# A change to a kernel

A Trainium2 kernel in raw Bass. Each change is traced through the code before it is run; then its result is given, and at the end why.

## The inputs

From the reference program:

~~~python
kernel_name = 'mk_conv_seq_d1_conv_nhwc192_r2_188ace'
~~~

The reference program's inputs, by name, type and shape:

~~~text
x: float32 [8, 64, 64, 96]
L0_conv_u_w: float32 [288, 96]
L0_conv_u_b: float32 [288]
L0_conv_v_w: float32 [288, 96]
L0_conv_v_b: float32 [288]
L0_conv_o_w: float32 [96, 288]
L0_conv_o_b: float32 [96]
L0_conv_rpe1_pos_w: float32 [256, 1]
L0_conv_rpe1_pos_b: float32 [256]
L0_conv_rpe1_lw: float32 [3, 256, 256]
L0_conv_rpe1_lb: float32 [3, 256]
L0_conv_rpe1_out_w: float32 [288, 256]
L0_conv_rpe1_out_b: float32 [288]
L0_conv_rpe2_pos_w: float32 [256, 1]
L0_conv_rpe2_pos_b: float32 [256]
L0_conv_rpe2_lw: float32 [3, 256, 256]
L0_conv_rpe2_lb: float32 [3, 256]
L0_conv_rpe2_out_w: float32 [288, 256]
L0_conv_rpe2_out_b: float32 [288]
~~~

## The kernel

This version passes the check below. Parts that the changes do not touch are left out, as marked.

~~~python
import concourse.bass as bass
from concourse import mybir
from contextlib import ExitStack
IMAGES, HEIGHT, WIDTH, E = 8, 64, 64, 96
D = 288
RPE, LAYERS = 256, 3
EPS = 1e-8
TINY = 1e-30
P = 128
NB = 4
STEPS = HEIGHT // 2
HALVES = IMAGES // NB
ALL_STEPS = HALVES * STEPS
KE = E + 1
NCH = D // E
GROUP = 32
GROUPS = D // GROUP
UNIT = 8
GU = GROUP // UNIT
UNITS = D // UNIT
HALF_UNITS = 2 * UNITS
RC = RPE // P
TOK = NB * P
STATS = 8
SPC = ALL_STEPS // STATS
CH = 4
LAG_V, LAG_O = 2, 3
def tno_kernel(nc, x, u_wT, u_b, v_wT, v_b, o_wT, o_b, pos_w, pos_b, lwT, lb, out_wT, out_b, out):
    f32, f32r, i32 = mybir.dt.float32, mybir.dt.float32r, mybir.dt.int32
    ALU, ACT, AX = mybir.AluOpType, mybir.ActivationFunctionType, mybir.AxisListType
    ctx = ExitStack()
    with ctx:
        base = -(-nc.sbuf_base // 32) * 32
        def place(name, shape, offset, dtype=f32):
            return nc.alloc_sbuf_tensor_at(name, shape, dtype, offset=base + offset)
        V_BYTES = STEPS * D * NB * 4
        v = place("v", [P, STEPS, D, NB], 0)
        x_all = place("x_all", [P, STATS, SPC * NB, E], 0)
        x_sq = place("x_sq", [P, 2, SPC * NB, E], STATS * SPC * NB * E * 4)
        late = (STATS + 2) * SPC * NB * E * 4
        w_raw = place("w_raw", [KE, 2, D], late)
        n_ss = place("n_ss", [P, ALL_STEPS * NB], late + 2304)
        n_root = place("n_root", [P, ALL_STEPS * NB], late + 3328)
        n_inv = place("n_inv", [P, ALL_STEPS * NB], late + 4352)
        n_new = place("n_new", [P, ALL_STEPS * NB], late + 5376)
        HB = STEPS * GROUP * NB * 4
        vh = place("vh", [P, 2, STEPS, GROUP, NB], V_BYTES)
        toep = place("toep", [P, GU, UNIT, P], V_BYTES + 2 * HB)
        stage = place("stage", [P, 2, 64 * UNIT], V_BYTES + 2 * HB + 16384)
        region_end = V_BYTES + 2 * HB + 16384 + 4096
# ... lines 51 to 53 left out
        xn_b = place("xn_b", [P, 2, NB, E], V_BYTES + 27648)
        xh = place("xh", [KE, 2, TOK], V_BYTES + 32768, f32r)
        xl = place("xl", [KE, 2, TOK], V_BYTES + 36864, f32r)
        x_a = place("x_a", [P, 2, NB, E], V_BYTES + 40960)
        x_b = place("x_b", [P, CH, NB, E], V_BYTES + 44032)
        r_lw = place("r_lw", [P, 2, LAYERS, RC, RPE], V_BYTES)
        r_ow = place("r_ow", [P, 2, RC, D], V_BYTES + 12288)
        r_pos = place("r_pos", [P, P], V_BYTES + 16896)
        r_ones = place("r_ones", [P, P], V_BYTES + 17408)
# ... lines 63 to 75 left out
        wo = place("wo", [KE, NCH, P], region_end + 4608)
        ident = place("ident", [P, P], region_end + 6144)
        rn = place("rn", [P, ALL_STEPS * NB], region_end + 6656)
        assert base + region_end + 7680 <= nc.sbuf_usable_end
        ps = ctx.enter_context(nc.psum_tensor("ps", [P, 8, 512], f32))
        V_BANK = [0, 2]
        U_BANK = [0, 1, 2]
        Y_BANK = [4, 5, 3]
        X_BANK, O_BANK = 6, 7
        v_dram = nc.dram_tensor("v_dram", (HALVES, STEPS, P, D * NB), f32, kind="Internal").ap()
        y_dram = nc.dram_tensor("y_dram", (HALVES, STEPS, P, D * NB), f32, kind="Internal").ap()
        a_dram = nc.dram_tensor("a_dram", (2, UNITS, P, UNIT), f32, kind="Internal").ap()
        def by_column(dram, half):
            return dram[half].rearrange("t (q k w) m -> k (t q) w m", q=2, k=2)
        def sem(name):
            return ctx.enter_context(nc.semaphore(name))
        x_all_loaded = [sem(f"x_all_loaded{k}") for k in range(STATS)]
        weights_loaded, rpe_loaded = sem("weights_loaded"), sem("rpe_loaded")
        zeroed, consts_ready, positions = sem("zeroed"), sem("consts_ready"), sem("positions")
        squared, norms_summed, norms_rooted = sem("squared"), sem("norms_summed"), sem("norms_rooted")
        dve_chain = sem("dve_chain")
        rpe_squared, rpe_summed, rpe_rooted = sem("rpe_squared"), sem("rpe_summed"), sem("rpe_rooted")
        rpe_normed, rpe_layer = sem("rpe_normed"), sem("rpe_layer")
        a_ready, a_stored = sem("a_ready"), sem("a_stored")
        xa_loaded = [sem(f"xa_loaded{k}") for k in range(2)]
        xb_loaded = [sem(f"xb_loaded{k}") for k in range(CH)]
        x_scaled, x_transposed, xh_ready, xl_ready = (
            sem("x_scaled"), sem("x_transposed"), sem("xh_ready"), sem("xl_ready"))
# ... lines 104 to 116 left out
        def wait(engine, semaphore, count):
            if isinstance(count, int) and count <= 0:
                return
            engine.wait_ge(semaphore, count)
        def xs_a(half, t):
            return t if half == 0 else STEPS + 1 + 2 * t
        def xs_b(half, t):
            return STEPS + 2 * t if half == 0 else 3 * STEPS + t
        def chunks(engine, body):
            body(0, True)
            with engine.Fori(1, STEPS // CH) as c:
                body(c, False)
        def groups(engine, row_block, column_block):
            row_block(0, 0)
            with engine.Fori(0, (GROUPS - 1) // 2) as i:
                for k in range(2):
                    row_block(2 * i + (k + 1), GU + 2 * GU * (2 * i + k))
                    column_block(2 * i + k, k, 2 * GU + 2 * GU * (2 * i + k))
            column_block(GROUPS - 1, (GROUPS - 1) % 2, GU + 2 * GU * (GROUPS - 1))
        block = ctx.enter_context(nc.Block())
        @block.sync
        def _(sp):
# ... lines 139 to 142 left out
            sp.dma_start(r_pw[:, 0], pos_w).then_inc(rpe_loaded, 16)
            sp.dma_start(r_pw[:, 1], pos_b).then_inc(rpe_loaded, 16)
            sp.dma_start(r_lb[:], lb).then_inc(rpe_loaded, 16)
            for k in range(STATS):
                sp.dma_start(x_all[:, k].rearrange("p (s n) e -> p s (n e)", s=SPC),
                             x[SPC * k:SPC * (k + 1)].rearrange("s p m -> p s m")).then_inc(x_all_loaded[k], 16)
            for n, (w, b) in enumerate(((v_wT, v_b), (u_wT, u_b))):
                sp.dma_start(w_raw[0:E, n], w).then_inc(weights_loaded, 16)
                sp.dma_start(w_raw[E:KE, n], b).then_inc(weights_loaded, 16)
            sp.wait_ge(zeroed, 3)
            sp.dma_start(wo[0:E, :, 0:E], o_wT.rearrange("(k c) e -> c k e", c=E)).then_inc(weights_loaded, 16)
            sp.dma_start(wo[E:KE, 0, 0:E], o_b).then_inc(weights_loaded, 16)
            sp.wait_ge(a_ready, 2)
            for n in range(2):
                sp.dma_start(a_dram[n].rearrange("u k c -> k u c"),
                             r_a[:, n].rearrange("p (u c) -> p u c", c=UNIT)).then_inc(a_stored, 16)
            def load_a(half, t, r):
                wait(sp, x_transposed, xs_a(half, t) - (1 if half == 0 else 3))
                sp.dma_start(x_a[:, r % 2].rearrange("p n e -> p (n e)"),
                             x[bass.ds(STEPS * half + t, 1)].rearrange("s p m -> p (s m)")).then_inc(xa_loaded[r % 2], 16)
            def store_v(half, t):
                sp.wait_ge(v_ready, 2 * (STEPS * half + t) + 2)
                sp.dma_start(v_dram[half, bass.ds(t, 1)].rearrange("s p m -> p (s m)"),
                             v[:, bass.ds(t, 1)].rearrange("p s c n -> p (s c n)")).then_inc(v_stored, 16)
            def load_b(half, t, r, first):
                if half or not first:
# ... lines 169 to 174 left out
            def store_out(half, t, r):
                sp.wait_ge(o_ready, STEPS * half + t + 1)
                sp.dma_start(out[bass.ds(STEPS * half + t, 1)].rearrange("s p m -> p (s m)"),
                             x_b[:, r].rearrange("p n e -> p (n e)")).then_inc(o_stored[r], 16)
            def phase_a(c, first):
                for r in range(CH):
                    load_a(0, CH * c + r, r)
                    if not first or r >= LAG_V:
                        store_v(0, CH * c + (r - LAG_V))
            chunks(sp, phase_a)
            for t in range(STEPS - LAG_V, STEPS):
                store_v(0, t)
            def phase_c(half):
                sp.wait_ge(a_stored, 32)
                for k in range(CH if half else 0):
# ... lines 190 to 197 left out
                def load_vh(group, slot):
                    for k in range(2):
                        sp.dma_start(vh[64 * k:64 * k + 64, slot].rearrange("p w c n -> p w (c n)"),
                                     by_column(v_dram, half)[k][:, :, bass.ds(group * (GROUP * NB), GROUP * NB)]
                                     ).then_inc(vh_loaded[slot], 16)
                def store_yh(group, slot, n):
                    sp.wait_ge(conv_out, HALF_UNITS * half + n)
                    for k in range(2):
                        sp.dma_start(by_column(y_dram, half)[k][:, :, bass.ds(group * (GROUP * NB), GROUP * NB)],
                                     vh[64 * k:64 * k + 64, slot].rearrange("p w c n -> p w (c n)")
                                     ).then_inc(yh_stored, 16)
                def toeps(axis, group, n):
                    for u in range(GU):
                        load_toep(axis, group * GU + u, u, n + u)
# ... lines 212 to 214 left out
                toeps(0, 1, GU)
                load_vh(1, 1)
                toeps(1, 0, 2 * GU)
                done = 2 * GROUPS * 16 * half
                def later(group, slot):
                    n = GU + 2 * GU * (group - 1)
                    toeps(0, group, n)
                    store_yh(group - 2, slot, n)
                    toeps(1, group - 1, n + GU)
                    sp.wait_ge(yh_stored, done + 32 * (group - 1))
                    load_vh(group, slot)
                later(2, 0)
                with sp.Fori(0, (GROUPS - 3) // 2) as i:
                    for k in range(2):
                        later(2 * i + (3 + k), (3 + k) % 2)
                toeps(1, GROUPS - 1, GU + 2 * GU * (GROUPS - 1))
                store_yh(GROUPS - 2, (GROUPS - 2) % 2, GU + 2 * GU * (GROUPS - 1))
                store_yh(GROUPS - 1, (GROUPS - 1) % 2, HALF_UNITS)
                sp.wait_ge(yh_stored, done + 32 * GROUPS)
            def phase_b(half, with_a):
                def body(c, first):
                    for r in range(CH):
                        t = CH * c + r
                        load_b(half, t, r, first)
                        if with_a:
                            load_a(1, t, r)
                            if not first or r >= LAG_V:
                                store_v(1, CH * c + (r - LAG_V))
                        if not first or r >= LAG_O:
                            store_out(half, CH * c + (r - LAG_O), (r - LAG_O) % CH)
# ... lines 245 to 257 left out
        def _(pool):
# ... lines 259 to 262 left out
            nc.gpsimd.affine_select(out=ident[:], in_=ident[:], compare_op=ALU.not_equal, fill=1.0, base=0,
                                    pattern=[[-1, P]], channel_multiplier=1).then_inc(consts_ready, 1)
            nc.gpsimd.iota(r_posi[:], pattern=[[-1, P]], base=WIDTH - 1, channel_multiplier=0).then_inc(positions, 1)
            pool.wait_ge(positions, 1)
            nc.gpsimd.tensor_copy(r_pos[:], r_posi[:]).then_inc(positions, 1)
            def scale(half, t, source, target, loaded, count):
                pool.wait_ge(loaded, count)
                factor = rn[:, bass.ds((STEPS * half + t) * NB, NB)].unsqueeze(2).to_broadcast([P, NB, E])
                nc.gpsimd.tensor_tensor(out=target, in0=source, in1=factor, op=ALU.mult).then_inc(x_scaled, 1)
            def scale_a(half, t, c, r):
                scale(half, t, x_a[:, r % 2], x_a[:, r % 2], xa_loaded[r % 2],
                      16 * (STEPS // 2) * half + 32 * c + (16 * (r // 2) + 16))
            def scale_b(half, t, c, r):
                back = xs_b(half, t) - (3 if half == 0 else 1)
                if not (isinstance(t, int) and t < 2):
                    pool.wait_ge(x_transposed, back)
                scale(half, t, x_b[:, r], xn_b[:, r % 2], xb_loaded[r], 16 * (STEPS // CH) * half + 16 * c + 16)
            pool.wait_ge(norms_rooted, 2)
            def phase_a(c, first):
                for r in range(CH):
                    scale_a(0, CH * c + r, c, r)
            chunks(pool, phase_a)
            def phase_b(half, with_a):
                def body(c, first):
                    for r in range(CH):
                        t = CH * c + r
                        scale_b(half, t, c, r)
                        pool.wait_ge(ysum_loaded[r % 2], 16 * (STEPS // 2) * half + 32 * c + (16 * (r // 2) + 16))
                        nc.gpsimd.tensor_tensor(out=ysum[:, r % 2].rearrange("p c n -> p (c n)"),
                                                in0=ysum[:, r % 2].rearrange("p c n -> p (c n)"),
                                                in1=v[:, bass.ds(t, 1)].rearrange("p s c n -> p (s c n)"),
                                                op=ALU.add).then_inc(ysum_ready, 1)
                        if with_a:
                            scale_a(1, t, c, r)
                chunks(pool, body)
            phase_b(0, True)
            phase_b(1, False)
        @block.scalar
        def _(act):
            for layer in range(LAYERS + 1):
                act.wait_ge(rpe_summed, layer + 1)
                nc.scalar.activation(r_root[:], ps[:, 0, 0:2 * P].rearrange("p (n k) -> p n k", n=2), ACT.Sqrt,
                                     scale=1.0 / RPE).then_inc(rpe_rooted, 1)
                for k in range(2 * layer, 2 * layer + 2):
                    act.wait_ge(x_all_loaded[k], 16)
                    wait(act, norms_summed, k - 1)
                    nc.scalar.activation(x_sq[:, k % 2], x_all[:, k], ACT.Square).then_inc(squared, 1)
            act.wait_ge(norms_summed, STATS)
            nc.scalar.activation(n_root[:], n_ss[:], ACT.Sqrt, scale=1.0 / E).then_inc(norms_rooted, 1)
            def high(xs, r):
                act.wait_ge(x_transposed, xs + 1)
                wait(act, x_projected, xs - 1)
                nc.scalar.copy(xh[0:E, r % 2], ps[0:E, X_BANK]).then_inc(xh_ready, 1)
            def silu_v(half, t, xs):
                for q in range(2):
                    if q == 0:
                        act.wait_ge(v_first, STEPS * half + t + 1)
                        if half:
                            act.wait_ge(ysum_ready, t + 1)
                    else:
                        act.wait_ge(x_projected, xs + 1)
                    nc.scalar.activation(
                        v[:, bass.ds(t, 1), :, 2 * q:2 * q + 2].rearrange("p s c n -> p (s c) n"),
                        ps[:, V_BANK[q]:V_BANK[q] + 2, 0:D].rearrange("p n c -> p c n"),
                        ACT.Silu).then_inc(v_ready, 1)
            def silu_u(half, t, xs):
                for k in range(NCH):
                    if k < NCH - 1:
                        act.wait_ge(u_part, (NCH - 1) * (STEPS * half + t) + (k + 1))
                    else:
                        act.wait_ge(x_projected, xs + 1)
                    wait(act, g_ready, NCH * (STEPS * half + t) - (NCH - 1 - k))
                    nc.scalar.activation(ut[:, k], ps[0:E, U_BANK[k]], ACT.Silu).then_inc(u_ready, 1)
            def phase_a(c, first):
                for r in range(CH):
                    t = CH * c + r
                    high(xs_a(0, t), r)
                    silu_v(0, t, xs_a(0, t))
            chunks(act, phase_a)
            def phase_c(half):
                def evacuate(n, u, target):
                    act.wait_ge(conv_done, HALF_UNITS * half + n + 1)
                    nc.scalar.copy(target, ps[:, 2 * u:2 * u + 2].rearrange(
                        "p k (c t n) -> p t (k c) n", c=NB, t=STEPS)).then_inc(conv_out, 1)
                def rows(group, n):
                    for u in range(GU):
                        evacuate(n + u, u, v[:, :, bass.ds(group * GROUP + u * UNIT, UNIT), :])
                def columns(group, slot, n):
                    for u in range(GU):
                        evacuate(n + u, u, vh[:, slot, :, u * UNIT:(u + 1) * UNIT, :])
                groups(act, rows, columns)
            def phase_b(half, with_a):
                def body(c, first):
                    for r in range(CH):
                        t = CH * c + r
                        high(xs_b(half, t), 0 if with_a else r)
                        silu_u(half, t, xs_b(half, t))
                        if with_a:
                            high(xs_a(1, t), 1)
                            silu_v(1, t, xs_a(1, t))
                chunks(act, body)
            phase_c(0)
            phase_b(0, True)
            phase_c(1)
            phase_b(1, False)
        @block.vector
        def _(dve):
            links = [0]
            def link(instruction):
                links[0] += 1
                instruction.then_inc(dve_chain, 1)
                dve.wait_ge(dve_chain, links[0])
            def inverse(target, root, inv, new, total, scale):
                link(nc.vector.tensor_scalar_max(root, root, TINY))
                link(nc.vector.reciprocal(inv, root))
                link(nc.vector.scalar_tensor_tensor(out=new, in0=total, scalar=scale, in1=inv,
                                                    op0=ALU.mult, op1=ALU.mult))
                link(nc.vector.tensor_tensor(out=new, in0=new, in1=root, op=ALU.add))
                link(nc.vector.tensor_scalar(new, new, 0.5, EPS, ALU.mult, ALU.add))
                return nc.vector.reciprocal(target, new)
            def sum_squares(k):
                dve.wait_ge(squared, k + 1)
                nc.vector.reduce_sum(n_ss[:, SPC * NB * k:SPC * NB * (k + 1)], x_sq[:, k % 2],
                                     axis=AX.X).then_inc(norms_summed, 1)
            dve.wait_ge(rpe_loaded, 9 * 16)
            dve.wait_ge(positions, 2)
            for n in range(2):
                for c in range(RC):
                    last = nc.vector.tensor_scalar(r_h[:, n, c], r_pos[:], r_pw[:, 0, n, c:c + 1],
                                                   r_pw[:, 1, n, c:c + 1], ALU.mult, ALU.add)
            link(last)
            for layer in range(LAYERS + 1):
                nc.vector.tensor_tensor(out=r_sq[:], in0=r_h[:], in1=r_h[:], op=ALU.mult).then_inc(rpe_squared, 1)
                for k in range(2 * layer - 2, 2 * layer):
                    if k >= 0:
                        sum_squares(k)
                dve.wait_ge(rpe_rooted, layer + 1)
                link(inverse(r_inv[:], r_root[:], r_inv[:], r_new[:],
                             ps[:, 0, 0:2 * P].rearrange("p (n k) -> p n k", n=2), 1.0 / RPE))
# ... lines 402 to 412 left out
                else:
                    for n in range(2):
                        nc.vector.tensor_copy(r_a[:, n], ps[:, 2 + n, 0:D]).then_inc(a_ready, 1)
            for k in range(STATS - 2, STATS):
                sum_squares(k)
            dve.wait_ge(norms_rooted, 1)
            inverse(rn[:], n_root[:], n_inv[:], n_new[:], n_ss[:], 1.0 / E).then_inc(norms_rooted, 1)
            dve.wait_ge(weights_loaded, 6 * 16)
            for n, w in enumerate((wv, wu)):
                link(nc.vector.tensor_copy(w[:, 0], w_raw[:, n]))
                link(nc.vector.tensor_tensor(out=w[:, 1], in0=w_raw[:, n], in1=w[:, 0].bitcast(f32), op=ALU.subtract))
            def bias_rows():
                nc.vector.memset(xh[E:KE].bitcast(f32), 1.0).then_inc(rows_set, 1)
                nc.vector.memset(xl[E:KE].bitcast(f32), 0.0).then_inc(rows_set, 1)
            def low(xs, r):
                dve.wait_ge(xh_ready, xs + 1)
                nc.vector.tensor_tensor(out=xl[0:E, r % 2], in0=ps[0:E, X_BANK], in1=xh[0:E, r % 2].bitcast(f32),
                                        op=ALU.subtract).then_inc(xl_ready, 1)
            bias_rows()
            def phase_a(c, first):
                for r in range(CH):
                    low(xs_a(0, CH * c + r), r)
            chunks(dve, phase_a)
            def phase_c(half):
                dve.wait_ge(x_projected, STEPS if half == 0 else 3 * STEPS)
                for k in range(CH if half else 0):
                    dve.wait_ge(o_stored[k], 16 * STEPS // CH)
                nc.vector.memset(toep[0:64, :, :, 64:P], 0.0).then_inc(toep_zeroed, 1)
                nc.vector.memset(toep[64:P, :, :, 0:64], 0.0).then_inc(toep_zeroed, 1)
# ... lines 442 to 449 left out
                def loads(n):
                    return 16 * (2 * GROUPS * half) + (16 // GU) * n + 16
# ... lines 452 to 458 left out
            def phase_b(half, with_a):
                dve.wait_ge(yh_stored, 32 * GROUPS * (half + 1))
                bias_rows()
                nc.vector.memset(g[E:KE, :, 0], 1.0).then_inc(rows_set, 1)
                def body(c, first):
                    for r in range(CH):
                        t = CH * c + r
                        m = STEPS * half + t
                        low(xs_b(half, t), 0 if with_a else r)
                        wait(dve, o_projected, m - 1)
                        for k in range(NCH):
                            dve.wait_ge(u_ready, NCH * m + (k + 1))
                            dve.wait_ge(y_transposed, NCH * m + (k + 1))
                            nc.vector.tensor_tensor(out=g[0:E, r % 2, k], in0=ps[0:E, Y_BANK[k]], in1=ut[:, k],
                                                    op=ALU.mult).then_inc(g_ready, 1)
                        if with_a:
                            low(xs_a(1, t), 1)
                        if not first or r > 0:
                            add_x(m - 1, (r - 1) % CH)
                chunks(dve, body)
                add_x(STEPS * half + STEPS - 1, CH - 1)
            def add_x(m, r):
                dve.wait_ge(o_projected, m + 1)
                nc.vector.tensor_tensor(out=x_b[:, r], in0=ps[:, O_BANK].rearrange("p (n e) -> p n e", n=NB)[:, :, 0:E],
                                        in1=x_b[:, r], op=ALU.add).then_inc(o_ready, 1)
# ... lines 484 to 488 left out
        def _(pe):
# ... lines 490 to 511 left out
            def transpose_x(xs, tile):
                pe.wait_ge(x_scaled, xs + 1)
                wait(pe, xl_ready, xs)
                for n in range(NB):
                    last = nc.tensor.transpose(ps[0:E, X_BANK, n * P:(n + 1) * P], tile[:, n], ident[:])
                last.then_inc(x_transposed, 1)
            SPLIT = ((0, 0), (1, 0), (0, 1))
            def project_v(half, t, xs, r):
                pe.wait_ge(xl_ready, xs + 1)
                if half:
                    m = t + 1
                    pe.wait_ge(u_ready, NCH * m)
                    pe.wait_ge(g_ready, NCH * m)
                for n in range(NB):
                    if n % 2 == 0:
                        wait(pe, v_ready, 2 * (STEPS * half + t) - 1 + n // 2)
                    for k, (xp, wp) in enumerate(SPLIT):
                        last = nc.tensor.matmul(ps[:, V_BANK[n // 2] + n % 2, 0:D], (xh, xl)[xp][:, r % 2, n * P:(n + 1) * P],
                                                wv[:, wp], start=(k == 0), stop=(k == len(SPLIT) - 1))
                    if n % 2:
                        last.then_inc(v_first if n == 1 else x_projected, 1)
            def project_u(half, t, xs, r):
                pe.wait_ge(xl_ready, xs + 1)
                wait(pe, u_ready, NCH * (STEPS * half + t))
                if half == 0:
                    pe.wait_ge(v_ready, 2 * STEPS + 2 * t)
                for k in range(NCH):
                    for s, (xp, wp) in enumerate(SPLIT):
                        last = nc.tensor.matmul(ps[0:E, U_BANK[k]], wu[:, wp, k * E:(k + 1) * E], (xh, xl)[xp][:, r % 2],
                                                start=(s == 0), stop=(s == len(SPLIT) - 1))
                    last.then_inc(u_part if k < NCH - 1 else x_projected, 1)
# ... lines 543 to 553 left out
            def project_out(m, r):
                pe.wait_ge(g_ready, NCH * (m + 1))
                wait(pe, o_ready, m)
                for n in range(NB):
                    for k in range(NCH):
                        rows = KE if k == 0 else E
                        last = nc.tensor.matmul(ps[:, O_BANK, n * P:(n + 1) * P], g[0:rows, r % 2, k, n * P:(n + 1) * P],
                                                wo[0:rows, k], start=(k == 0), stop=(k == NCH - 1))
                last.then_inc(o_projected, 1)
            pe.wait_ge(consts_ready, 1)
            pe.wait_ge(rows_set, 2)
            pe.wait_ge(weights_loaded, 6 * 16)
            def phase_a(c, first):
                for r in range(CH):
                    t = CH * c + r
                    transpose_x(xs_a(0, t), x_a[:, r % 2])
                    project_v(0, t, xs_a(0, t), r)
            chunks(pe, phase_a)
            def phase_c(half):
# ... lines 573 to 592 left out
            def phase_b(half, with_a):
                pe.wait_ge(conv_out, HALF_UNITS * (half + 1))
                pe.wait_ge(rows_set, 2 + 3 * (half + 1))
                def body(c, first):
                    for r in range(CH):
                        t = CH * c + r
                        m = STEPS * half + t
                        slot = 0 if with_a else r
                        transpose_x(xs_b(half, t), xn_b[:, r % 2])
                        transpose_y(half, t, r)
                        project_u(half, t, xs_b(half, t), slot)
                        if with_a:
                            transpose_x(xs_a(1, t), x_a[:, r % 2])
                        if not first or r > 0:
                            project_out(m - 1, r - 1)
                        if with_a:
                            project_v(1, t, xs_a(1, t), 1)
                chunks(pe, body)
                project_out(STEPS * half + STEPS - 1, CH - 1)
            phase_c(0)
# ... lines 613 to 615 left out
def kernel(**inputs):
# ... lines 617 to 635 left out
    for name, a in arrays.items():
        a = _np.ascontiguousarray(a)
        ins[f"in_{name}"] = a
        args.append(nc.dram_tensor(f"in_{name}", a.shape, _mybir.dt.from_np(a.dtype), kind="ExternalInput").ap())
    args.append(nc.dram_tensor("out_0", (ALL_STEPS, P, NB * E), _mybir.dt.float32, kind="ExternalOutput").ap())
# ... lines 641 to 645 left out
~~~

## The check

Each version is built for the chip and then run in the instruction-level simulator with its race detector on. The run must end, and the outputs must be finite and agree with the reference within bounds. A version can fail by a data race, a semaphore race, a deadlock, NaN or inf, wrong values, a read of memory that it has not written, or a refusal by the build. The simulator fills memory that was never written with NaN and refuses most reads of bytes that still belong to an earlier tile. The race detector takes semaphore waits and drains, with what follows from them, as order. Queue order serves between TensorE's matmuls and transposes, except in the row-tile case below; on another engine it does not order a compute instruction's write after an earlier compute instruction's read, whatever the distance. It also counts as data races, when nothing orders them, two engines on one PSUM bank and 32-partition quadrant, reads included; two matmuls from different row tiles of one tiling mode into one bank and quadrant; and two Pool instructions in which different Q7 cores both read or both write the same 16 partitions, the cores being counted from each operand's start partition. A wait on an engine's compute instruction covers its earlier compute instructions. Most reads of SBUF or PSUM bytes last written under another tensor's name are refused, padding included.

## Change 1, to the kernel above

~~~diff
--- before.py
+++ after.py
@@ -21,9 +21,9 @@
 HALF_UNITS = 2 * UNITS
 RC = RPE // P
 TOK = NB * P
-STATS = 8
-SPC = ALL_STEPS // STATS
 CH = 4
+NORMS = (CH, 2)
+ROOT_GUESS = 0x1FBD1DF5
 LAG_V, LAG_O = 2, 3
 def tno_kernel(nc, x, u_wT, u_b, v_wT, v_b, o_wT, o_b, pos_w, pos_b, lwT, lb, out_wT, out_b, out):
     f32, f32r, i32 = mybir.dt.float32, mybir.dt.float32r, mybir.dt.int32
@@ -35,14 +35,8 @@
             return nc.alloc_sbuf_tensor_at(name, shape, dtype, offset=base + offset)
         V_BYTES = STEPS * D * NB * 4
         v = place("v", [P, STEPS, D, NB], 0)
-        x_all = place("x_all", [P, STATS, SPC * NB, E], 0)
-        x_sq = place("x_sq", [P, 2, SPC * NB, E], STATS * SPC * NB * E * 4)
-        late = (STATS + 2) * SPC * NB * E * 4
-        w_raw = place("w_raw", [KE, 2, D], late)
-        n_ss = place("n_ss", [P, ALL_STEPS * NB], late + 2304)
-        n_root = place("n_root", [P, ALL_STEPS * NB], late + 3328)
-        n_inv = place("n_inv", [P, ALL_STEPS * NB], late + 4352)
-        n_new = place("n_new", [P, ALL_STEPS * NB], late + 5376)
+        w_raw = place("w_raw", [KE, 2, D], 0)
+        x_all = place("x_all", [P, STEPS, NB, E], V_BYTES - STEPS * NB * E * 4)
         HB = STEPS * GROUP * NB * 4
         vh = place("vh", [P, 2, STEPS, GROUP, NB], V_BYTES)
         toep = place("toep", [P, GU, UNIT, P], V_BYTES + 2 * HB)
@@ -56,6 +50,7 @@
         xl = place("xl", [KE, 2, TOK], V_BYTES + 36864, f32r)
         x_a = place("x_a", [P, 2, NB, E], V_BYTES + 40960)
         x_b = place("x_b", [P, CH, NB, E], V_BYTES + 44032)
+        x_sq = place("x_sq", [P, CH * NB, E], V_BYTES + 44032)
         r_lw = place("r_lw", [P, 2, LAYERS, RC, RPE], V_BYTES)
         r_ow = place("r_ow", [P, 2, RC, D], V_BYTES + 12288)
         r_pos = place("r_pos", [P, P], V_BYTES + 16896)
@@ -76,7 +71,9 @@
         wo = place("wo", [KE, NCH, P], region_end + 4608)
         ident = place("ident", [P, P], region_end + 6144)
         rn = place("rn", [P, ALL_STEPS * NB], region_end + 6656)
-        assert base + region_end + 7680 <= nc.sbuf_usable_end
+        x_n = place("x_n", [P, NORMS[1] * NB, E], region_end + 7680)
+        n_tmp = place("n_tmp", [P, 4, CH * NB], region_end + 10752)
+        assert base + region_end + 11008 <= nc.sbuf_usable_end
         ps = ctx.enter_context(nc.psum_tensor("ps", [P, 8, 512], f32))
         V_BANK = [0, 2]
         U_BANK = [0, 1, 2]
@@ -89,14 +86,15 @@
             return dram[half].rearrange("t (q k w) m -> k (t q) w m", q=2, k=2)
         def sem(name):
             return ctx.enter_context(nc.semaphore(name))
-        x_all_loaded = [sem(f"x_all_loaded{k}") for k in range(STATS)]
+        x_all_loaded = sem("x_all_loaded")
         weights_loaded, rpe_loaded = sem("weights_loaded"), sem("rpe_loaded")
         zeroed, consts_ready, positions = sem("zeroed"), sem("consts_ready"), sem("positions")
-        squared, norms_summed, norms_rooted = sem("squared"), sem("norms_summed"), sem("norms_rooted")
-        dve_chain = sem("dve_chain")
+        dve_chain, norm_chain = sem("dve_chain"), sem("norm_chain")
         rpe_squared, rpe_summed, rpe_rooted = sem("rpe_squared"), sem("rpe_summed"), sem("rpe_rooted")
         rpe_normed, rpe_layer = sem("rpe_normed"), sem("rpe_layer")
         a_ready, a_stored = sem("a_ready"), sem("a_stored")
+        xn_loaded, squared, norms_summed, norms_ready = (
+            sem("xn_loaded"), sem("squared"), sem("norms_summed"), sem("norms_ready"))
         xa_loaded = [sem(f"xa_loaded{k}") for k in range(2)]
         xb_loaded = [sem(f"xb_loaded{k}") for k in range(CH)]
         x_scaled, x_transposed, xh_ready, xl_ready = (
@@ -123,9 +121,10 @@
         def xs_b(half, t):
             return STEPS + 2 * t if half == 0 else 3 * STEPS + t
         def chunks(engine, body):
-            body(0, True)
-            with engine.Fori(1, STEPS // CH) as c:
-                body(c, False)
+            body(0, True, False)
+            with engine.Fori(1, STEPS // CH - 1) as c:
+                body(c, False, False)
+            body(STEPS // CH - 1, False, True)
         def groups(engine, row_block, column_block):
             row_block(0, 0)
             with engine.Fori(0, (GROUPS - 1) // 2) as i:
@@ -143,23 +142,29 @@
             sp.dma_start(r_pw[:, 0], pos_w).then_inc(rpe_loaded, 16)
             sp.dma_start(r_pw[:, 1], pos_b).then_inc(rpe_loaded, 16)
             sp.dma_start(r_lb[:], lb).then_inc(rpe_loaded, 16)
-            for k in range(STATS):
-                sp.dma_start(x_all[:, k].rearrange("p (s n) e -> p s (n e)", s=SPC),
-                             x[SPC * k:SPC * (k + 1)].rearrange("s p m -> p s m")).then_inc(x_all_loaded[k], 16)
             for n, (w, b) in enumerate(((v_wT, v_b), (u_wT, u_b))):
                 sp.dma_start(w_raw[0:E, n], w).then_inc(weights_loaded, 16)
                 sp.dma_start(w_raw[E:KE, n], b).then_inc(weights_loaded, 16)
             sp.wait_ge(zeroed, 3)
             sp.dma_start(wo[0:E, :, 0:E], o_wT.rearrange("(k c) e -> c k e", c=E)).then_inc(weights_loaded, 16)
             sp.dma_start(wo[E:KE, 0, 0:E], o_b).then_inc(weights_loaded, 16)
+            for c in range(STEPS // CH):
+                wait(sp, x_all_loaded, 16 * c)
+                sp.dma_start(x_all[:, CH * c:CH * (c + 1)].rearrange("p s n e -> p s (n e)"),
+                             x[CH * c:CH * (c + 1)].rearrange("s p m -> p s m")).then_inc(x_all_loaded, 16)
             sp.wait_ge(a_ready, 2)
             for n in range(2):
                 sp.dma_start(a_dram[n].rearrange("u k c -> k u c"),
                              r_a[:, n].rearrange("p (u c) -> p u c", c=UNIT)).then_inc(a_stored, 16)
-            def load_a(half, t, r):
-                wait(sp, x_transposed, xs_a(half, t) - (1 if half == 0 else 3))
+            def load_a(t, r):
+                sp.wait_ge(x_transposed, xs_a(1, t) - 3)
                 sp.dma_start(x_a[:, r % 2].rearrange("p n e -> p (n e)"),
-                             x[bass.ds(STEPS * half + t, 1)].rearrange("s p m -> p (s m)")).then_inc(xa_loaded[r % 2], 16)
+                             x[bass.ds(STEPS + t, 1)].rearrange("s p m -> p (s m)")).then_inc(xa_loaded[r % 2], 16)
+            def load_norms(j):
+                wait(sp, norms_summed, STEPS // NORMS[0] + j)
+                sp.dma_start(x_n[:].rearrange("p (s n) e -> p s (n e)", n=NB),
+                             x[bass.ds(STEPS + NORMS[1] * j, NORMS[1])].rearrange("s p m -> p s m")
+                             ).then_inc(xn_loaded, 16)
             def store_v(half, t):
                 sp.wait_ge(v_ready, 2 * (STEPS * half + t) + 2)
                 sp.dma_start(v_dram[half, bass.ds(t, 1)].rearrange("s p m -> p (s m)"),
@@ -176,14 +181,11 @@
                 sp.wait_ge(o_ready, STEPS * half + t + 1)
                 sp.dma_start(out[bass.ds(STEPS * half + t, 1)].rearrange("s p m -> p (s m)"),
                              x_b[:, r].rearrange("p n e -> p (n e)")).then_inc(o_stored[r], 16)
-            def phase_a(c, first):
+            def phase_a(c, first, last):
                 for r in range(CH):
-                    load_a(0, CH * c + r, r)
-                    if not first or r >= LAG_V:
-                        store_v(0, CH * c + (r - LAG_V))
+                    store_v(0, CH * c + r)
             chunks(sp, phase_a)
-            for t in range(STEPS - LAG_V, STEPS):
-                store_v(0, t)
+            load_norms(0)
             def phase_c(half):
                 sp.wait_ge(a_stored, 32)
                 for k in range(CH if half else 0):
@@ -215,29 +217,33 @@
                 toeps(0, 1, GU)
                 load_vh(1, 1)
                 toeps(1, 0, 2 * GU)
+                toeps(0, 2, 3 * GU)
                 done = 2 * GROUPS * 16 * half
-                def later(group, slot):
+                def later(group, slot, last=False):
                     n = GU + 2 * GU * (group - 1)
-                    toeps(0, group, n)
                     store_yh(group - 2, slot, n)
                     toeps(1, group - 1, n + GU)
+                    if not last:
+                        toeps(0, group + 1, n + 2 * GU)
                     sp.wait_ge(yh_stored, done + 32 * (group - 1))
                     load_vh(group, slot)
-                later(2, 0)
                 with sp.Fori(0, (GROUPS - 3) // 2) as i:
                     for k in range(2):
-                        later(2 * i + (3 + k), (3 + k) % 2)
+                        later(2 * i + (2 + k), k)
+                later(GROUPS - 1, (GROUPS - 1) % 2, True)
                 toeps(1, GROUPS - 1, GU + 2 * GU * (GROUPS - 1))
                 store_yh(GROUPS - 2, (GROUPS - 2) % 2, GU + 2 * GU * (GROUPS - 1))
                 store_yh(GROUPS - 1, (GROUPS - 1) % 2, HALF_UNITS)
                 sp.wait_ge(yh_stored, done + 32 * GROUPS)
             def phase_b(half, with_a):
-                def body(c, first):
+                def body(c, first, last):
                     for r in range(CH):
                         t = CH * c + r
                         load_b(half, t, r, first)
                         if with_a:
-                            load_a(1, t, r)
+                            load_a(t, r)
+                            if r % 2 == 0 and not (last and r == CH - 2):
+                                load_norms(2 * c + (r // 2 + 1))
                             if not first or r >= LAG_V:
                                 store_v(1, CH * c + (r - LAG_V))
                         if not first or r >= LAG_O:
@@ -265,35 +271,58 @@
             nc.gpsimd.iota(r_posi[:], pattern=[[-1, P]], base=WIDTH - 1, channel_multiplier=0).then_inc(positions, 1)
             pool.wait_ge(positions, 1)
             nc.gpsimd.tensor_copy(r_pos[:], r_posi[:]).then_inc(positions, 1)
-            def scale(half, t, source, target, loaded, count):
-                pool.wait_ge(loaded, count)
+            def scale(half, t, source, target):
                 factor = rn[:, bass.ds((STEPS * half + t) * NB, NB)].unsqueeze(2).to_broadcast([P, NB, E])
                 nc.gpsimd.tensor_tensor(out=target, in0=source, in1=factor, op=ALU.mult).then_inc(x_scaled, 1)
-            def scale_a(half, t, c, r):
-                scale(half, t, x_a[:, r % 2], x_a[:, r % 2], xa_loaded[r % 2],
-                      16 * (STEPS // 2) * half + 32 * c + (16 * (r // 2) + 16))
+            def scale_a0(t, c, r):
+                pool.wait_ge(norms_ready, c + 1)
+                wait(pool, x_transposed, t - 1)
+                scale(0, t, x_all[:, bass.ds(t, 1)].rearrange("p s n e -> p (s n) e"), x_a[:, r % 2])
+            def scale_a1(t, c, r):
+                pool.wait_ge(norms_ready, STEPS // NORMS[0] + 2 * c + (r // 2 + 1))
+                pool.wait_ge(xa_loaded[r % 2], 32 * c + (16 * (r // 2) + 16))
+                scale(1, t, x_a[:, r % 2], x_a[:, r % 2])
+            def square(source, target):
+                nc.gpsimd.tensor_tensor(out=target, in0=source, in1=source, op=ALU.mult).then_inc(squared, 1)
+            def square_a0(c):
+                pool.wait_ge(x_all_loaded, 16 * (c + 1))
+                wait(pool, norms_summed, c)
+                square(x_all[:, bass.ds(CH * c, CH)].rearrange("p s n e -> p (s n) e"), x_sq[:])
+            def square_a1(j):
+                pool.wait_ge(xn_loaded, 16 * (j + 1))
+                square(x_n[:], x_n[:])
             def scale_b(half, t, c, r):
                 back = xs_b(half, t) - (3 if half == 0 else 1)
                 if not (isinstance(t, int) and t < 2):
                     pool.wait_ge(x_transposed, back)
-                scale(half, t, x_b[:, r], xn_b[:, r % 2], xb_loaded[r], 16 * (STEPS // CH) * half + 16 * c + 16)
-            pool.wait_ge(norms_rooted, 2)
-            def phase_a(c, first):
+                pool.wait_ge(xb_loaded[r], 16 * (STEPS // CH) * half + 16 * c + 16)
+                scale(half, t, x_b[:, r], xn_b[:, r % 2])
+            square_a0(0)
+            def phase_a(c, first, last):
+                if not last:
+                    square_a0(c + 1)
                 for r in range(CH):
-                    scale_a(0, CH * c + r, c, r)
+                    scale_a0(CH * c + r, c, r)
             chunks(pool, phase_a)
+            square_a1(0)
             def phase_b(half, with_a):
-                def body(c, first):
+                scale_b(half, 0, 0, 0)
+                def body(c, first, last):
                     for r in range(CH):
                         t = CH * c + r
-                        scale_b(half, t, c, r)
                         pool.wait_ge(ysum_loaded[r % 2], 16 * (STEPS // 2) * half + 32 * c + (16 * (r // 2) + 16))
                         nc.gpsimd.tensor_tensor(out=ysum[:, r % 2].rearrange("p c n -> p (c n)"),
                                                 in0=ysum[:, r % 2].rearrange("p c n -> p (c n)"),
                                                 in1=v[:, bass.ds(t, 1)].rearrange("p s c n -> p (s c n)"),
                                                 op=ALU.add).then_inc(ysum_ready, 1)
                         if with_a:
-                            scale_a(1, t, c, r)
+                            if r % 2 == 0 and not (last and r == CH - 2):
+                                square_a1(2 * c + (r // 2 + 1))
+                            scale_a1(t, c, r)
+                        if r < CH - 1:
+                            scale_b(half, t + 1, c, r + 1)
+                        elif not last:
+                            scale_b(half, t + 1, c + 1, 0)
                 chunks(pool, body)
             phase_b(0, True)
             phase_b(1, False)
@@ -303,12 +332,6 @@
                 act.wait_ge(rpe_summed, layer + 1)
                 nc.scalar.activation(r_root[:], ps[:, 0, 0:2 * P].rearrange("p (n k) -> p n k", n=2), ACT.Sqrt,
                                      scale=1.0 / RPE).then_inc(rpe_rooted, 1)
-                for k in range(2 * layer, 2 * layer + 2):
-                    act.wait_ge(x_all_loaded[k], 16)
-                    wait(act, norms_summed, k - 1)
-                    nc.scalar.activation(x_sq[:, k % 2], x_all[:, k], ACT.Square).then_inc(squared, 1)
-            act.wait_ge(norms_summed, STATS)
-            nc.scalar.activation(n_root[:], n_ss[:], ACT.Sqrt, scale=1.0 / E).then_inc(norms_rooted, 1)
             def high(xs, r):
                 act.wait_ge(x_transposed, xs + 1)
                 wait(act, x_projected, xs - 1)
@@ -333,10 +356,12 @@
                         act.wait_ge(x_projected, xs + 1)
                     wait(act, g_ready, NCH * (STEPS * half + t) - (NCH - 1 - k))
                     nc.scalar.activation(ut[:, k], ps[0:E, U_BANK[k]], ACT.Silu).then_inc(u_ready, 1)
-            def phase_a(c, first):
+            high(xs_a(0, 0), 0)
+            def phase_a(c, first, last):
                 for r in range(CH):
                     t = CH * c + r
-                    high(xs_a(0, t), r)
+                    if not (last and r == CH - 1):
+                        high(xs_a(0, t + 1), r + 1)
                     silu_v(0, t, xs_a(0, t))
             chunks(act, phase_a)
             def phase_c(half):
@@ -352,14 +377,21 @@
                         evacuate(n + u, u, vh[:, slot, :, u * UNIT:(u + 1) * UNIT, :])
                 groups(act, rows, columns)
             def phase_b(half, with_a):
-                def body(c, first):
+                high(xs_b(half, 0), 0)
+                def body(c, first, last):
                     for r in range(CH):
                         t = CH * c + r
-                        high(xs_b(half, t), 0 if with_a else r)
-                        silu_u(half, t, xs_b(half, t))
+                        more = not (last and r == CH - 1)
                         if with_a:
                             high(xs_a(1, t), 1)
+                            silu_u(half, t, xs_b(half, t))
+                            if more:
+                                high(xs_b(half, t + 1), 0)
                             silu_v(1, t, xs_a(1, t))
+                        else:
+                            if more:
+                                high(xs_b(half, t + 1), r + 1)
+                            silu_u(half, t, xs_b(half, t))
                 chunks(act, body)
             phase_c(0)
             phase_b(0, True)
@@ -380,10 +412,6 @@
                 link(nc.vector.tensor_tensor(out=new, in0=new, in1=root, op=ALU.add))
                 link(nc.vector.tensor_scalar(new, new, 0.5, EPS, ALU.mult, ALU.add))
                 return nc.vector.reciprocal(target, new)
-            def sum_squares(k):
-                dve.wait_ge(squared, k + 1)
-                nc.vector.reduce_sum(n_ss[:, SPC * NB * k:SPC * NB * (k + 1)], x_sq[:, k % 2],
-                                     axis=AX.X).then_inc(norms_summed, 1)
             dve.wait_ge(rpe_loaded, 9 * 16)
             dve.wait_ge(positions, 2)
             for n in range(2):
@@ -393,9 +421,6 @@
             link(last)
             for layer in range(LAYERS + 1):
                 nc.vector.tensor_tensor(out=r_sq[:], in0=r_h[:], in1=r_h[:], op=ALU.mult).then_inc(rpe_squared, 1)
-                for k in range(2 * layer - 2, 2 * layer):
-                    if k >= 0:
-                        sum_squares(k)
                 dve.wait_ge(rpe_rooted, layer + 1)
                 link(inverse(r_inv[:], r_root[:], r_inv[:], r_new[:],
                              ps[:, 0, 0:2 * P].rearrange("p (n k) -> p n k", n=2), 1.0 / RPE))
@@ -413,10 +438,6 @@
                 else:
                     for n in range(2):
                         nc.vector.tensor_copy(r_a[:, n], ps[:, 2 + n, 0:D]).then_inc(a_ready, 1)
-            for k in range(STATS - 2, STATS):
-                sum_squares(k)
-            dve.wait_ge(norms_rooted, 1)
-            inverse(rn[:], n_root[:], n_inv[:], n_new[:], n_ss[:], 1.0 / E).then_inc(norms_rooted, 1)
             dve.wait_ge(weights_loaded, 6 * 16)
             for n, w in enumerate((wv, wu)):
                 link(nc.vector.tensor_copy(w[:, 0], w_raw[:, n]))
@@ -424,15 +445,49 @@
             def bias_rows():
                 nc.vector.memset(xh[E:KE].bitcast(f32), 1.0).then_inc(rows_set, 1)
                 nc.vector.memset(xl[E:KE].bitcast(f32), 0.0).then_inc(rows_set, 1)
+            def norms(parts, first_step, steps, x2, batch):
+                cols = steps * NB
+                target = rn[:, bass.ds(first_step * NB, cols)]
+                total, root, inv = (n_tmp[:, k, 0:cols] for k in range(3))
+                ints = mybir.dt.int32
+                ops = [lambda: nc.vector.tensor_scalar(total, total, 1.0 / E, None, ALU.mult),
+                       lambda: nc.vector.tensor_scalar(root.bitcast(ints), total.bitcast(ints), 1, None,
+                                                       ALU.logical_shift_right),
+                       lambda: nc.vector.tensor_scalar(root.bitcast(ints), root.bitcast(ints), float(ROOT_GUESS), None,
+                                                       ALU.add),
+                       lambda: nc.vector.tensor_scalar(root, root, 2.0, None, ALU.mult),
+                       lambda: nc.vector.tensor_scalar(total, total, 2.0, None, ALU.mult)]
+                for _ in range(3):
+                    ops += [lambda: nc.vector.reciprocal(inv, root),
+                            lambda: nc.vector.tensor_tensor(out=inv, in0=inv, in1=total, op=ALU.mult),
+                            lambda: nc.vector.scalar_tensor_tensor(out=root, in0=root, scalar=0.5, in1=inv,
+                                                                   op0=ALU.mult, op1=ALU.add)]
+                ops += [lambda: nc.vector.tensor_scalar(root, root, 0.5, EPS, ALU.mult, ALU.add)]
+                for part in parts:
+                    if part == 0:
+                        dve.wait_ge(squared, batch + 1)
+                        nc.vector.reduce_sum(total, x2, axis=AX.X).then_inc(norms_summed, 1)
+                        dve.wait_ge(norms_summed, batch + 1)
+                    for op in ops[7 * (part - 1):7 * part] if part else ():
+                        op().then_inc(norm_chain, 1)
+                        dve.wait_ge(norm_chain, len(ops) * batch + ops.index(op) + 1)
+                    if part == 3:
+                        nc.vector.reciprocal(target, root).then_inc(norms_ready, 1)
             def low(xs, r):
                 dve.wait_ge(xh_ready, xs + 1)
                 nc.vector.tensor_tensor(out=xl[0:E, r % 2], in0=ps[0:E, X_BANK], in1=xh[0:E, r % 2].bitcast(f32),
                                         op=ALU.subtract).then_inc(xl_ready, 1)
             bias_rows()
-            def phase_a(c, first):
+            norms((0, 1, 2, 3), 0, CH, x_sq[:], 0)
+            low(xs_a(0, 0), 0)
+            def phase_a(c, first, last):
                 for r in range(CH):
-                    low(xs_a(0, CH * c + r), r)
+                    if not (last and r == CH - 1):
+                        low(xs_a(0, CH * c + (r + 1)), r + 1)
+                    if not last:
+                        norms(((0,), (1,), (2, 3), ())[r], CH * (c + 1), CH, x_sq[:], c + 1)
             chunks(dve, phase_a)
+            norms((0, 1, 2, 3), STEPS, NORMS[1], x_n[:], STEPS // NORMS[0])
             def phase_c(half):
                 dve.wait_ge(x_projected, STEPS if half == 0 else 3 * STEPS)
                 for k in range(CH if half else 0):
@@ -460,21 +515,30 @@
                 dve.wait_ge(yh_stored, 32 * GROUPS * (half + 1))
                 bias_rows()
                 nc.vector.memset(g[E:KE, :, 0], 1.0).then_inc(rows_set, 1)
-                def body(c, first):
+                low(xs_b(half, 0), 0)
+                def body(c, first, last):
                     for r in range(CH):
                         t = CH * c + r
                         m = STEPS * half + t
-                        low(xs_b(half, t), 0 if with_a else r)
+                        more = not (last and r == CH - 1)
+                        if with_a:
+                            low(xs_a(1, t), 1)
+                        elif more:
+                            low(xs_b(half, t + 1), r + 1)
                         wait(dve, o_projected, m - 1)
                         for k in range(NCH):
                             dve.wait_ge(u_ready, NCH * m + (k + 1))
                             dve.wait_ge(y_transposed, NCH * m + (k + 1))
                             nc.vector.tensor_tensor(out=g[0:E, r % 2, k], in0=ps[0:E, Y_BANK[k]], in1=ut[:, k],
                                                     op=ALU.mult).then_inc(g_ready, 1)
-                        if with_a:
-                            low(xs_a(1, t), 1)
                         if not first or r > 0:
                             add_x(m - 1, (r - 1) % CH)
+                        if with_a:
+                            if more:
+                                low(xs_b(half, t + 1), 0)
+                            if not (last and r >= CH - 2):
+                                j = 2 * c + (r // 2 + 1)
+                                norms(((0, 1), (2, 3))[r % 2], STEPS + 2 * j, NORMS[1], x_n[:], STEPS // NORMS[0] + j)
                 chunks(dve, body)
                 add_x(STEPS * half + STEPS - 1, CH - 1)
             def add_x(m, r):
@@ -563,10 +627,12 @@
             pe.wait_ge(consts_ready, 1)
             pe.wait_ge(rows_set, 2)
             pe.wait_ge(weights_loaded, 6 * 16)
-            def phase_a(c, first):
+            transpose_x(xs_a(0, 0), x_a[:, 0])
+            def phase_a(c, first, last):
                 for r in range(CH):
                     t = CH * c + r
-                    transpose_x(xs_a(0, t), x_a[:, r % 2])
+                    if not (last and r == CH - 1):
+                        transpose_x(xs_a(0, t + 1), x_a[:, (r + 1) % 2])
                     project_v(0, t, xs_a(0, t), r)
             chunks(pe, phase_a)
             def phase_c(half):
@@ -593,19 +659,23 @@
             def phase_b(half, with_a):
                 pe.wait_ge(conv_out, HALF_UNITS * (half + 1))
                 pe.wait_ge(rows_set, 2 + 3 * (half + 1))
-                def body(c, first):
+                transpose_x(xs_b(half, 0), xn_b[:, 0])
+                def body(c, first, last):
                     for r in range(CH):
                         t = CH * c + r
                         m = STEPS * half + t
-                        slot = 0 if with_a else r
-                        transpose_x(xs_b(half, t), xn_b[:, r % 2])
+                        more = not (last and r == CH - 1)
                         transpose_y(half, t, r)
-                        project_u(half, t, xs_b(half, t), slot)
                         if with_a:
                             transpose_x(xs_a(1, t), x_a[:, r % 2])
+                        elif more:
+                            transpose_x(xs_b(half, t + 1), xn_b[:, (r + 1) % 2])
+                        project_u(half, t, xs_b(half, t), 0 if with_a else r)
                         if not first or r > 0:
                             project_out(m - 1, r - 1)
                         if with_a:
+                            if more:
+                                transpose_x(xs_b(half, t + 1), xn_b[:, (r + 1) % 2])
                             project_v(1, t, xs_a(1, t), 1)
                 chunks(pe, body)
                 project_out(STEPS * half + STEPS - 1, CH - 1)
~~~

### Trace

1. Hunks in order.
- Constants: STATS and SPC go; NORMS=(4,2) and ROOT_GUESS arrive.
- Placement: w_raw at 0, x_all now 32 steps at the end of v, x_sq on x_b's bytes, x_n and n_tmp after rn.
- Semaphores: one x_all_loaded; norm_chain, xn_loaded, norms_ready; norms_rooted removed.
- chunks: last trip peeled.
- SP: chunked x_all loads, load_a for half 1 only, load_norms, toeps one group earlier.
- Pool: squares, scale_a0 from x_all, scale_b one step ahead.
- ACT: Square and the norm Sqrt removed; high one step ahead.
- DVE: norms() by Newton steps; low one step ahead.
- PE: transpose_x one step ahead.

2. Space. V_BYTES = 32·288·4·4 = 147456; HB = 16384; region_end = 147456+32768+16384+4096 = 200704. x_n takes 2·4·96·4 = 3072 from 7680 to 10752; n_tmp takes 4·16·4 = 256, to 11008. The top is 211712 + base. The Trainium skill gives about 208 KiB usable, 212992 bytes, so 1280 bytes remain for base. The exact value of base is not printed; no overflow is shown.

3. Does v overwrite x_all too early? x_all starts at 98304, 1536 bytes a step; v[t] starts at 4608t. So v[t] covers x_all steps 3t-64 to 3t-62: t=21 covers 0 and 1, t=31 covers 29 to 31. Always 3t-62 ≤ t. silu_v(t) waits `v_first`, after project_v's `xl_ready, xs + 1`, after high, transpose and scale(t). Pool's earlier squares and its load waits lie behind that scale. Closed. w_raw lies under v[0]; DVE's linked reads precede low(0), hence silu_v(0).

4. x_sq occupies V+44032 to V+50176, the bytes of x_b, some of toep, and 1024 bytes of stage. square_a0(0) can now run during the RPE work; the printed r_ buffers end at V+17920, and lines 63-75 are left out. Later, DVE's toep memsets wait x_projected 32, and SP reaches phase_c after store_v(0,31), beyond every x_sq read. x_b is rewritten by DMA under its own name (load_b partly left out).

5. Phase A by hand. square_a0(0) waits x_all_loaded 16; DVE batch 0 gives norms_summed 1 and norms_ready 1. Pool c=0: square_a0(1) waits 32 and norms_summed 1, then scales 0 to 3. DVE c=0: low(1) and batch 1's sum, low(2) and part 1, low(3) and parts 2,3, then low(4). Scale 4 needs norms_ready 2, given before low(4); square_a0(2) needs norms_summed 2, given at r=0. At c=6, square_a0(7) waits 128; c=7 issues none. No cycle.

6. x_a and xh reuse in phase A. scale_a0(t) waits x_transposed t-1, which is transpose t-2, the last reader of the slot. high(t+1) waits x_projected t, which is project_v(t-1), the last reader of its xh slot. PE transposes t+1 after xl_ready t+1, so both readers of bank 6 have ended. project_v(t-1), which also waits xl_ready t and stands behind transpose t, needs of ACT only earlier high and silu_v, so high(t+1)'s wait for it does not lock.

7. norms(). The list has 5+9+1 = 15 ops; slices 0:7, 7:14, 14:21 give 7, 7, 1. Lambdas are distinct, so `ops.index(op)` is right, and the wait is 15·batch+index+1. Does the next batch write root while the final reciprocal still reads it? That reciprocal has no wait of its own. The next reduce_sum is followed by `dve.wait_ge(norms_summed, batch + 1)`, and a wait on an engine's compute instruction covers its earlier compute instructions. total's last reader is op 12, already waited. Closed.

8. Values. With s the guess and T = total/E, root=2s and total=2T. Each trip gives 0.5·2s + 2T/(2s) = s+T/s, twice the Newton step. Finally root/2+EPS, then reciprocal: 1/(sqrt(T)+EPS). The integer add runs in fp32; near 5·10^8 it loses a few low bits of a mere guess. The shift is a raw-bit operation on int32, exact by the Trainium skill's VectorE scalar-operand page. Three steps from a guess within a few percent reach fp32 accuracy.

9. x_n in half 1. load_norms(j) waits norms_summed 8+j, the sum of batch 7+j. For j=0 the last phase-A sum suffices; for j=1 it is batch 8, done before phase_c on DVE. square_a1(j) waits 16(j+1), so one DMA at a time counts. scale_a1 waits 9+j with j=2c+r//2. Batch j=1 is summed in DVE body 0 and finished in body 1; scale_a1(2) wants 10. In the middle, c=3 r=2,3 computes j=8 for t=16. At the end c=7 r=0,1 computes j=15; SP, Pool and DVE all stop there. Counts agree.

10. Phase B(0) order. x_scaled goes b0, a0, b1, a1, matching xs 32+2t and 33+2t. PE does transpose_y(t), a(t), project_u(t), project_out(t-1), b(t+1), project_v(t). high_a(t) waits x_projected 32+2t, project_v(t-1), which frees slot 1; high_b(t+1) waits 33+2t, project_u(t), which frees slot 0. DVE takes low_a(t), g(t), add_x(t-1), low_b(t+1), then norms.
Can it lock? scale_b(t+1) needs load_b(t+1), which SP reaches after store_v(t-2) and store_out(t-3), both of earlier bodies; load_norms there needs sums from body t-2. project_v(t) needs g(t), before low_b(t+1). No cycle in the printed lines.

11. Buffers of phase B. scale_b(t) waits 29+2t, the transpose of t-2 that read xn_b; half 1 waits 95+t likewise. load_a waits 30+2t, transpose a(t-2). For t=0 that is only 30 where 31 is wanted, but SP has already waited through v_ready 64. x_b is read by scale_b before add_x, whose o_projected lies behind it.

12. PSUM. project_u waits `v_ready, 2 * STEPS + 2 * t`; project_v waits u_ready and g_ready for this t. Y bank 3 against silu_v(t-1) rests on transpose_y, whose body is left out; its place after project_v(t-1) is kept, and the removed transpose in front waited only on x_scaled and xl_ready, so no v_ready wait was lost there.

13. Half 1 alone: high(t+1) waits x_projected 96+t, project_u(t-1), the slot's reader; PE's transpose t+1 waits low(t). The peeled last trip makes no t=32.

14. Toeplitz loads. The n sequence stays 0, GU, 2GU, 3GU and on; groups 2 to 7 run in the loop with slot k, then group 8 in slot 0. toeps(0, group+1) now precedes load_vh(group). The preceding columns(group-1) use vh(group-1), loaded earlier, and rows use v, so no circle is seen; load_toep, pair and unit are left out.

15. Riskiest new access: silu_v writing v over x_all, closed by `pe.wait_ge(xl_ready, xs + 1)` behind scale(t). No fault follows from the printed lines; the thin space margin and hidden helpers remain. The forecast is a pass.

Verdict before the run: it passes the check (chance of passing: 77 in 100).

### Result

The version passed the check.

## Why change 1 passed

A near version deadlocked:

~~~text
DeadlockException: Deadlock detected!
simulate(): machine quiescent with 8 timeline(s) still parked — deadlock:
  Core 0: ACT waits for PE, PE waits for PL, PL waits for DVE, DVE waits for ACT.
  The program has branches, so an instruction said to be still to come may never run.
  Core 0: ACT is stuck at I-2075 (EventSemaphore, just before kernel.py:338): x_transposed (Sem126) is 4 and must be >= 5. PE I-4696 (Matmult, kernel.py:580) would add 1, but comes 4 instructions after I-4692, where PE is stuck; 43 more instructions would add to it.
[cut]
~~~

From that version to this one:

~~~diff
--- before.py
+++ after.py
@@ -486,5 +486,5 @@
                         low(xs_a(0, CH * c + (r + 1)), r + 1)
                     if not last:
-                        norms((r,), CH * (c + 1), CH, x_sq[:], c + 1)
+                        norms(((0,), (1,), (2, 3), ())[r], CH * (c + 1), CH, x_sq[:], c + 1)
             chunks(dve, phase_a)
             norms((0, 1, 2, 3), STEPS, NORMS[1], x_n[:], STEPS // NORMS[0])
~~~

The place most easily broken is the hand-over between norm batches in phase A. Pool's `scale_a0` for t=4 waits `pool.wait_ge(norms_ready, c + 1)`, which is 2 at c=1, and only part 3 of batch 1 raises it. DVE runs `low(4)` at c=0, r=3, and that needs the whole chain from t=4: scale, transpose, `high`.

`norms(((0,), (1,), (2, 3), ())[r], ...)` puts part 3 at r=2, behind `low(3)` and ahead of `low(4)`, so norms_ready reaches 2 first.

The near version used `norms((r,), ...)`, putting part 3 at r=3, after `low(4)`. Its message shows the ring: ACT waits for PE, PE for PL, PL for DVE, DVE for ACT, with x_transposed at 4 and needing 5, the transpose of t=4. The semaphores of the other three waits are not printed; likely they are x_scaled, norms_ready and xh_ready.

The deciding rule comes from the code: a queue that waits in `low` cannot issue the later instruction that its own wait depends on. The Trainium skill agrees that VectorE's queue is strict FIFO. The simulator pass settles nothing about a chip.

The trace in hindsight. The forecast was right. Step 5 decided it: "Scale 4 needs norms_ready 2, given before low(4)" is exactly the order that the near version lacked.

The result settles the doubt of step 2: the build accepted the layout with 1280 bytes left for base. It also shows that the left-out lines behind steps 4, 12 and 14 (the unprinted placements, `load_b`, `transpose_y`, `load_toep`, `pair`, `unit`) did no harm in this run. Those steps rested partly on unseen code.

To carry over. When work that feeds a later step is split into parts and spread over a software-pipelined loop, check that the part raising the ready count is issued before that engine's own first wait that depends on it, at each batch boundary.
